# A change to a kernel

A Trainium2 kernel in raw Bass for eight cores. Each change is traced through the code before it is run; then its result is given, and at the end why.

## The inputs

From the reference program:

~~~python
kernel_name = 'mk_recurrent_d1_jaxref_4096_84cf19'
def setup_inputs(seed: int = 0):
    np.random.seed(seed)
    _w = jnp.asarray
    def _L0_attn_setup():
        import math
        import jax, jax.numpy as jnp
        import numpy as np
        NUM_HEADS = 32
        HIDDEN = 4096
        HEAD_DIM = HIDDEN // NUM_HEADS
        NEG_INF = -1e+30
        def _alibi_slopes(n: int) -> jnp.ndarray:
            cp2 = 2 ** math.floor(math.log2(n))
            base = 2.0 ** (-2.0 ** (-(math.log2(cp2) - 3)))
            slopes = base ** np.arange(1, cp2 + 1, dtype=np.float64)
            if cp2 != n:
                extra_base = 2.0 ** (-2.0 ** (-(math.log2(2 * cp2) - 3)))
                rem = min(cp2, n - cp2)
                extra = extra_base ** np.arange(1, 1 + 2 * rem, 2, dtype=np.float64)
                slopes = np.concatenate([slopes, extra])
            return jnp.asarray(slopes, dtype=jnp.float32)
        key = jax.random.key(seed)
        k1, k2, k3 = jax.random.split(key, 3)
        B, S = (2, 2048)
        hidden_states = jax.random.normal(k1, (B, S, HIDDEN), dtype=jnp.float32)
        Wqkv = jax.random.normal(k2, (HIDDEN, NUM_HEADS * HEAD_DIM + 2 * HEAD_DIM), dtype=jnp.float32) * 0.02
        Wo = jax.random.normal(k3, (HIDDEN, HIDDEN), dtype=jnp.float32) * 0.02
        return {'hidden_states': hidden_states, 'Wqkv': Wqkv, 'Wo': Wo}
    _L0_attn_in = _L0_attn_setup()
    def _L0_ffn_setup():
        import jax, jax.numpy as jnp
        import numpy as np
        HIDDEN = 4096
        INTER = 11008
        SPARSITY = 0.5
        def _ternary_weight(key, out_dim, in_dim, sparsity):
            k_mask, k_sign = jax.random.split(key)
            nonzero = jax.random.bernoulli(k_mask, 1.0 - sparsity, (out_dim, in_dim))
            sign = jnp.where(jax.random.bernoulli(k_sign, 0.5, (out_dim, in_dim)), 1.0, -1.0)
            return (nonzero * sign).astype(jnp.float32)
        key = jax.random.key(seed)
        kx, kg, ku, kd, ksg, ksu, ksd = jax.random.split(key, 7)
        x = jax.random.normal(kx, (4, 2048, HIDDEN), dtype=jnp.float32)
        Wg = _ternary_weight(kg, INTER, HIDDEN, SPARSITY)
        Wu = _ternary_weight(ku, INTER, HIDDEN, SPARSITY)
        Wd = _ternary_weight(kd, HIDDEN, INTER, SPARSITY)
        ag = jax.random.uniform(ksg, (INTER,), dtype=jnp.float32, minval=0.5, maxval=1.5) / np.sqrt(HIDDEN)
        au = jax.random.uniform(ksu, (INTER,), dtype=jnp.float32, minval=0.5, maxval=1.5) / np.sqrt(HIDDEN)
        ad = jax.random.uniform(ksd, (HIDDEN,), dtype=jnp.float32, minval=0.5, maxval=1.5) / np.sqrt(INTER)
        return {'x': x, 'Wg': Wg, 'Wu': Wu, 'Wd': Wd, 'ag': ag, 'au': au, 'ad': ad}
    _L0_ffn_in = _L0_ffn_setup()
    _d = {
        "L0_attn_hidden_states": _L0_attn_in["hidden_states"],
        "L0_attn_Wqkv": _L0_attn_in["Wqkv"],
        "L0_attn_Wo": _L0_attn_in["Wo"],
        "L0_ffn_Wg": _L0_ffn_in["Wg"],
        "L0_ffn_Wu": _L0_ffn_in["Wu"],
        "L0_ffn_Wd": _L0_ffn_in["Wd"],
        "L0_ffn_ag": _L0_ffn_in["ag"],
        "L0_ffn_au": _L0_ffn_in["au"],
        "L0_ffn_ad": _L0_ffn_in["ad"],
    }
    _x0 = _d["L0_attn_hidden_states"]
    _d["L0_attn_hidden_states"] = jax.random.normal(jax.random.fold_in(jax.random.key(seed), 1), (2, 4096, 4096), dtype=_x0.dtype)
    del _x0
    return _d
~~~

## The kernel

This version passes the check below.

~~~python
import math
from contextlib import ExitStack
import numpy as np
import concourse.bass as bass
import concourse.mybir as mybir
from concourse.bass_utils import run_bass_kernel_spmd
F32 = mybir.dt.float32
BF16 = mybir.dt.bfloat16
AF = mybir.ActivationFunctionType
ALU = mybir.AluOpType
AX = mybir.AxisListType
B, S, HID, NH, DH, INTER = 2, 4096, 4096, 32, 128, 11008
HC = HID // 128
IC = INTER // 128
NBLK = S // 128
OWN = 32
TQ = NBLK * OWN
OTH = 128 - OWN
SCALE = 1.0 / math.sqrt(DH)
EPS = 1e-5
NEG = -1e30
NU = 2 * NH
SLOTS = 32
LAG = 4
RING = 4
TAIL = 5
FIRST = 12
LNM = 14
def _alibi_slopes(n=NH):
    cp2 = 2 ** math.floor(math.log2(n))
    base = 2.0 ** (-(2.0 ** (-(math.log2(cp2) - 3))))
    slopes = base ** np.arange(1, cp2 + 1, dtype=np.float64)
    if cp2 != n:
        extra_base = 2.0 ** (-(2.0 ** (-(math.log2(2 * cp2) - 3))))
        rem = min(cp2, n - cp2)
        extra = extra_base ** np.arange(1, 1 + 2 * rem, 2, dtype=np.float64)
        slopes = np.concatenate([slopes, extra])
    return slopes.astype(np.float64)
SLOPES = _alibi_slopes()
NCH = (16, 32)
def width(half, c):
    return 512 - 32 * (c - 16 * half) if c >= 16 * half else 512
UOFF = ([], [])
UTOT = []
for _h in (0, 1):
    _o = 0
    for _c in range(NCH[_h]):
        UOFF[_h].append(_o)
        _o += width(_h, _c)
    UTOT.append(_o)
def cum(n):
    return 48 * (n // 2) + 16 * (n % 2)
def slot_chunk(n, t):
    if n < 0 or n >= NU:
        return None
    if n % 2 == 1:
        return t
    return t // 2 if t % 2 == 0 else None
M = {}
_c = 16512
def _put(name, nbytes):
    global _c
    M[name] = _c
    _c = (_c + nbytes + 31) // 32 * 32
_put("ones_bf", 256); _put("I_bf", 256); _put("idf", 512)
_put("ag_t", 344); _put("au_t", 344); _put("ad_t", 128)
_put("kpos", 128); _put("skp", 256); _put("mask", 128)
_put("bst", 384); _put("mv", 16); _put("varp", 8); _put("lcol", 8); _put("rstd", 8)
_put("mx", 16); _put("mhi", 8); _put("mlo", 8)
assert _c <= 19840, _c
M["xn"] = 19840
M["ktsb"] = 85376
M["vk"] = 93568
M["u0"] = 101760
M["u1"] = 119168
M["acc"] = 169344
M["mb"] = 173440
M["qt"] = 177536
M["rz"] = 181632
M["at"] = 183680
M["wring"] = 185728
M["sgs"] = 218496
M["hst"] = 222592
M["xtile"] = 101760
M["xntok"] = 134528
M["vT"] = 142720
M["wkv"] = 150912
M["xcv"] = 167296
assert M["xcv"] + 16384 <= M["at"]
M["atT"] = 101760
M["wo"] = 167296
M["sst"] = 183680
M["hA"] = 19840
M["hB"] = 191872
M["hC"] = 101760
M["wd"] = 159104
M["gE"] = 181632
M["sE"] = 183680
M["xE"] = 187776
assert M["xE"] + 4096 <= 191872 and M["hB"] + 18 * 2048 <= 229344
WDP = ((0, 22), (22, 44), (44, 65), (65, 86))
HLOADS = [("hA", 0, 10), ("hA", 10, 20), ("hA", 20, 30), ("hA", 30, 40),
          ("hB", 40, 49), ("hB", 49, 58),
          ("hC", 58, 67), ("hC", 67, 76), ("hC", 76, 86)]
S_BK = (4, 5)
PV_BK, RS_BK = 6, 7
def main_items():
    ffn = [(kind, ic) for ic in range(IC) for kind in ("g", "u")]
    items, done = ffn[:FIRST] + [("q", 0)], FIRST
    start = 32 * (FIRST + 1)
    total = 32 * (len(ffn) + NH - TAIL) - start
    for h in range(1, NH):
        at = start + total * (2 * h - 1) // (NU + 1)
        upto = (at // 32 - 1 - h) // 2 * 2
        items += ffn[done:upto] + [("q", h)]
        done = upto
    return items + ffn[done:]
ITEMS = main_items()
NPAIR = 32 * len(ITEMS)
def other_runs(x):
    runs, o = [], 256 * x
    while o < 256 * (x + 1):
        blk, r = o // OTH, o % OTH
        n = min(OTH - r, 256 * (x + 1) - o)
        whole = (256 * (x + 1) - o) // OTH
        if r == 0 and whole > 1:
            runs.append((o - 256 * x, whole * OTH, blk, 0, whole))
            o += whole * OTH
        else:
            runs.append((o - 256 * x, n, blk, r, 1))
            o += n
    return runs
def x_buf(i):
    return i % 3 if i < 8 else i % 2
def x_turn(i):
    return sum(x_buf(j) == x_buf(i) for j in range(i + 1))
def x_after(i):
    return next((j for j in range(i + 1, 32) if x_buf(j) == x_buf(i)), None)
def schedule():
    ev = []
    pos, released = 64, 0
    def main(upto):
        nonlocal pos
        if upto > pos:
            ev.append(("m", pos, upto))
            pos = upto
    def release():
        nonlocal released
        while released < pos // 32:
            ev.append(("rel", released))
            released += 1
    for i in range(8):
        ev.append(("ln", i))
        ev.append(("nm", i))
        if i >= 4:
            ev.append(("mh", (i - 4) // 2, 0, 16 * (i % 2), 16 * (i % 2) + 16))
        for g in range(8):
            ev.append(("tr", i, g))
        if i in (3, 7):
            ev.append(("kv", i // 4))
    ev.append(("mh", 0, 1, 0, 32))
    ev.append(("mh", 1, 1, 0, 32))
    for i in range(8, 32):
        ev.append(("ln", i))
        ev.append(("nm", i))
        release()
        for g in range(8):
            ev.append(("tr", i, g))
            main(pos + (1 if g < 7 else LNM - 7))
        if i % 2 == 1:
            ev.append(("kv", 2 + (i - 8) // 2))
    for q in range(8):
        ev.append(("vt", q))
        main(pos + 1)
    main(32 * (FIRST + 1))
    release()
    bound = 12
    start = pos
    total = NPAIR - start - 32 * TAIL
    for n in range(NU + 1):
        base = start + total * n // (NU + 1)
        share = start + total * (n + 1) // (NU + 1) - base - bound
        load = []
        for t in range(SLOTS):
            w = 300
            for m in (n - 1, n):
                c = slot_chunk(m, t)
                w += 0 if c is None else width(m % 2, c)
            load.append(w)
        acc = 0
        for t in range(SLOTS):
            ev.append(("pair", n, t))
            release()
            acc += load[t]
            main(base + share * acc // sum(load))
        main(base + share + 8)
        ev.append(("top", n))
        release()
        main(base + share + bound)
        ev.append(("spread", n))
    while pos < NPAIR:
        main(min(NPAIR, (pos // 32 + 1) * 32))
        release()
    return ev
def build_nc():
    nc = bass.Bass("TRN2", target_bir_lowering=False)
    def din(name, shape):
        return nc.dram_tensor(name, shape, F32, kind="ExternalInput").ap()
    x_own = din("x_own", [TQ, HID])
    x_oth = din("x_oth", [S - TQ, HID])
    x_ownT = din("x_ownT", [HC, 128, TQ])
    wq4 = din("wq4", [NH, 128, HC, 128])
    wkv4 = din("wkv4", [2, 128, HC, 128])
    wg4 = din("wg4", [IC, 128, HC, 128])
    wu4 = din("wu4", [IC, 128, HC, 128])
    wd4 = din("wd4", [HC, 128, IC, 128])
    wo4 = din("wo4", [HC, 128, NH, 128])
    agd = din("agd", [128, IC])
    aud = din("aud", [128, IC])
    addv = din("addv", [128, HC])
    kposd = din("kposd", [128, NBLK])
    maskd = din("maskd", [128, OWN])
    ident = din("ident", [128, 128])
    outT = nc.dram_tensor("outT", [HC, 128, TQ], F32, kind="ExternalOutput").ap()
    h_d = nc.dram_tensor("h_d", [IC, 128, TQ], BF16, kind="Internal").ap()
    at_d = nc.dram_tensor("at_d", [NH, 128, TQ], BF16, kind="Internal").ap()
    s_d = nc.dram_tensor("s_d", [HC, 128, TQ], F32, kind="Internal").ap()
    def sb(name, shape, dt, at=None, off=0):
        return nc.alloc_sbuf_tensor_at(name, shape, dt, offset=M[at or name] + off).ap()
    ones_bf = sb("ones_bf", [128, 128], BF16)
    I_bf = sb("I_bf", [128, 128], BF16)
    idf = sb("idf", [128, 128], F32)
    ag_t = sb("ag_t", [128, IC], F32)
    au_t = sb("au_t", [128, IC], F32)
    ad_t = sb("ad_t", [128, HC], F32)
    kpos = sb("kpos", [128, NBLK], F32)
    skp = sb("skp", [128, 2, NBLK], F32)
    mask = sb("mask", [128, OWN], F32)
    bst = sb("bst", [128, 2, 48], F32)
    mv = sb("mv", [128, 2, 2], F32)
    varp = sb("varp", [128, 2, 1], F32)
    lcol = sb("lcol", [128, 2, 1], F32)
    rstd = sb("rstd", [128, 2, 1], F32)
    mx = sb("mx", [128, 4], F32)
    mhi = sb("mhi", [128, 4], BF16)
    mlo = sb("mlo", [128, 4], BF16)
    xn = sb("xn", [128, HC, TQ], BF16)
    ktsb = sb("ktsb", [128, S], BF16)
    vk = sb("vk", [128, NBLK, 128], BF16)
    ub = [sb("u0", [128, UTOT[0]], F32), sb("u1", [128, UTOT[1]], F32)]
    pb = [sb("p0", [128, 2 * UTOT[0]], BF16, at="u0"),
          sb("p1", [128, 2 * UTOT[1]], BF16, at="u1")]
    acc = sb("acc", [128, 2, 512], F32)
    mb = sb("mb", [128, 2, 512], F32)
    qt = sb("qt", [128, 2, TQ], BF16)
    rz = sb("rz", [128, 512], F32)
    at = sb("at", [128, 2, 512], BF16)
    wring = sb("wring", [128, RING, HC, 128], BF16)
    sgs = sb("sgs", [128, 2, 512], F32)
    hst = sb("hst", [128, 2, TQ], BF16)
    xtile = [sb(f"xtile{i}", [128, HID], F32, at="xtile", off=i * 16384) for i in (0, 1)]
    xtile.append(sb("xtile2", [128, HID], F32, at="xcv"))
    xntok = sb("xntok", [128, HID], BF16)
    vT = sb("vT", [128, S], BF16)
    wkv = sb("wkv", [128, 2, HC, 128], BF16)
    xcv = sb("xcv", [128, HC, 256], BF16)
    atT = sb("atT", [128, NH, TQ], BF16)
    wo = sb("wo", [128, 2, HC, 128], BF16)
    sst = sb("sst", [128, 2, TQ], F32)
    hreg = {"hA": (sb("hA", [128, 40, TQ], BF16), 0),
            "hB": (sb("hB", [128, 18, TQ], BF16), 40),
            "hC": (sb("hC", [128, 28, TQ], BF16), 58)}
    wd = sb("wd", [128, 4, 22, 128], BF16)
    gE = sb("gE", [128, 512], F32)
    sE = sb("sE", [128, 2, 512], F32)
    xE = sb("xE", [128, 2, 512], F32)
    def hview(ic, half):
        reg = "hA" if ic < 40 else "hB" if ic < 58 else "hC"
        t, o = hreg[reg]
        return t[:, ic - o, 512 * half:512 * half + 512]
    ktv = ktsb.rearrange("d (j r) -> d j r", r=128)
    vTv = vT.rearrange("d (j r) -> d j r", r=128)
    P = nc.alloc_psum_tensor("P", [128, 8, 512], F32).ap()
    est = ExitStack()
    SM = {}
    names = ["c0", "c1", "c2", "c3", "c4", "c5", "c6", "c7", "ones",
             "x0", "x1", "x2", "bs", "mvs", "stat", "ln", "rstd", "xn", "trp", "trev", "wkv", "kv",
             "kve", "vtp", "vte",
             "qt", "skp", "s", "u", "mk", "ac", "acc", "tm", "mxr", "mh", "mx",
             "mbp", "mbe", "w", "p", "pv", "rs", "rz", "at", "atd0", "atd1",
             "w0", "w1", "w2", "w3", "fm", "sil", "h", "hd0", "hd1",
             "atl", "wo0", "wo1", "om", "oa", "ob", "sd0", "sd1",
             "wd0", "wd1", "wd2", "wd3", "ea", "dm", "gE", "gs", "o", "sl0", "sl1",
             "xl0", "xl1", "out0", "out1"]
    names += [f"hl{j}" for j in range(len(HLOADS))]
    for s_ in names:
        SM[s_] = est.enter_context(nc.semaphore("s_" + s_))
    sched = schedule()
    with nc.Block() as block:
        @block.sync
        def _(q):
            consts = ((idf, ident), (ag_t, agd), (au_t, aud), (ad_t, addv), (kpos, kposd),
                      (mask, maskd))
            for j, (dst, src) in enumerate(consts):
                q.dma_start(dst[:], src[:, :]).then_inc(SM[f"c{j}"], 16)
            def x_load(i):
                src = (x_own[i * 128:(i + 1) * 128, :] if i < 8
                       else x_oth[(i - 8) * 128:(i - 7) * 128, :])
                q.dma_start(xtile[x_buf(i)][:], src).then_inc(SM[f"x{x_buf(i)}"], 16)
            def at_store(m):
                q.wait_ge(SM["at"], m + 1)
                q.dma_start(at_d[m // 2, :, 512 * (m % 2):512 * (m % 2) + 512], at[:, m % 2, :]
                            ).then_inc(SM[f"atd{m % 2}"], 16)
                if m == NU - 1:
                    q.wait_ge(SM["atd0"], 16 * NH)
                    q.wait_ge(SM["atd1"], 16 * NH)
                    q.wait_ge(SM["pv"], cum(NU))
                    q.wait_ge(SM["rs"], NU)
                    for j in range(8):
                        q.dma_start(atT[:, 4 * j:4 * j + 4, :],
                                    at_d[4 * j:4 * j + 4, :, :].rearrange("h d t -> d h t")
                                    ).then_inc(SM["atl"], 16)
            def h_store(ic):
                q.wait_ge(SM["h"], ic + 1)
                q.dma_start(h_d[ic, :, :], hst[:, ic % 2, :]).then_inc(SM[f"hd{ic % 2}"], 16)
            x_load(0)
            x_load(1)
            x_load(2)
            for ev in sched:
                if ev[0] == "nm" and x_after(ev[1]) is not None:
                    q.wait_ge(SM["xn"], ev[1] + 1)
                    x_load(x_after(ev[1]))
                elif ev[0] == "spread" and ev[1] >= 1:
                    at_store(ev[1] - 1)
                elif ev[0] == "rel" and ITEMS[ev[1]][0] == "u":
                    h_store(ITEMS[ev[1]][1])
            q.wait_ge(SM["hd0"], 16 * 43)
            q.wait_ge(SM["hd1"], 16 * 43)
            q.wait_ge(SM["fm"], len(ITEMS))
            for j, (reg, lo, hi) in enumerate(HLOADS[:6]):
                t, o = hreg[reg]
                q.dma_start(t[:, lo - o:hi - o, :],
                            h_d[lo:hi, :, :].rearrange("c p t -> p c t")
                            ).then_inc(SM[f"hl{j}"], 16)
            for oc in range(HC):
                q.wait_ge(SM["oa"], oc + 1)
                q.wait_ge(SM["ob"], oc + 1)
                q.dma_start(s_d[oc, :, :], sst[:, oc % 2, :]).then_inc(SM[f"sd{oc % 2}"], 16)
            for j, (reg, lo, hi) in enumerate(HLOADS):
                if j >= 6:
                    t, o = hreg[reg]
                    q.dma_start(t[:, lo - o:hi - o, :],
                                h_d[lo:hi, :, :].rearrange("c p t -> p c t")
                                ).then_inc(SM[f"hl{j}"], 16)
            q.wait_ge(SM["sd0"], 16 * 16)
            q.wait_ge(SM["sd1"], 16 * 16)
            for e in range(2 * HC + 2):
                if e >= 2:
                    oc, half = (e - 2) // 2, e % 2
                    q.wait_ge(SM["o"], e - 1)
                    q.dma_start(outT[oc, :, 512 * half:512 * half + 512], xE[:, half, :]
                                ).then_inc(SM[f"out{half}"], 16)
                if e < 2 * HC:
                    oc, half = e // 2, e % 2
                    q.dma_start(sE[:, half, :], s_d[oc, :, 512 * half:512 * half + 512]
                                ).then_inc(SM[f"sl{half}"], 16)
                    if e >= 2:
                        q.wait_ge(SM[f"out{half}"], 16 * oc)
                    q.dma_start(xE[:, half, :], x_ownT[oc, :, 512 * half:512 * half + 512]
                                ).then_inc(SM[f"xl{half}"], 16)
            q.wait_ge(SM["out0"], 16 * HC)
            q.wait_ge(SM["out1"], 16 * HC)
        @block.gpsimd
        def _(g):
            g.dma_start(I_bf[:], ident[:, :]).then_inc(SM["c6"], 16)
            g.wait_ge(SM["x1"], 16)
            for f in range(2):
                g.dma_start(wkv[:, f, :, :], wkv4[f, :, :, :]).then_inc(SM["wkv"], 16)
            for k, (kind, idx) in enumerate(ITEMS):
                if k >= RING:
                    g.wait_ge(SM["fm"], k - RING + 1)
                src = {"q": wq4, "g": wg4, "u": wu4}[kind][idx, :, :, :]
                g.dma_start(wring[:, k % RING, :, :], src).then_inc(SM[f"w{k % RING}"], 16)
            g.wait_ge(SM["at"], NU)
            for oc in range(HC):
                if oc >= 2:
                    g.wait_ge(SM["om"], oc - 1)
                g.dma_start(wo[:, oc % 2, :, :], wo4[oc, :, :, :]
                            ).then_inc(SM[f"wo{oc % 2}"], 16)
            g.wait_ge(SM["om"], HC)
            for oc in range(HC):
                for pc, (lo, hi) in enumerate(WDP):
                    if oc >= 1:
                        g.wait_ge(SM["dm"], 4 * (oc - 1) + pc + 1)
                    g.dma_start(wd[:, pc, 0:hi - lo, :], wd4[oc, :, lo:hi, :]
                                ).then_inc(SM[f"wd{pc}"], 16)
        @block.tensor
        def _(t):
            t.wait_ge(SM["c6"], 16)
            t.wait_ge(SM["c0"], 16)
            t.wait_ge(SM["ones"], 1)
            def tr(i, g):
                k = 8 * i + g
                t.wait_ge(SM["xn"], i + 1)
                if k >= 2:
                    t.wait_ge(SM["trev"], k - 1)
                for c in range(4):
                    cc = 4 * g + c
                    ins = t.matmul(P[:, S_BK[k % 2], c * 128:(c + 1) * 128],
                                   xntok[:, cc * 128:(cc + 1) * 128], I_bf[:],
                                   start=True, stop=True)
                ins.then_inc(SM["trp"], 1)
            def kv(x):
                t.wait_ge(SM["wkv"], 32)
                t.wait_ge(SM["trev"], 32 * (x + 1) if x < 2 else 64 + 16 * (x - 1))
                if x >= 1:
                    t.wait_ge(SM["kve"], 2 * x)
                for f in range(2):
                    for cc in range(HC):
                        if x < 2:
                            out = P[:, (PV_BK, RS_BK)[f], :]
                            rhs = xn[:, cc, 512 * x:512 * x + 512]
                        else:
                            out = P[:, (PV_BK, RS_BK)[f], 0:256]
                            rhs = xcv[:, cc, :]
                        ins = t.matmul(out, wkv[:, f, cc, :], rhs,
                                       start=(cc == 0), stop=(cc == HC - 1))
                    ins.then_inc(SM["kv"], 1)
            def vt(q):
                t.wait_ge(SM["kve"], 28)
                if q >= 2:
                    t.wait_ge(SM["vte"], q - 1)
                else:
                    t.wait_ge(SM["trev"], 256)
                for c in range(4):
                    j = 4 * q + c
                    ins = t.matmul(P[:, S_BK[q % 2], c * 128:(c + 1) * 128],
                                   vT[:, j * 128:(j + 1) * 128], I_bf[:], start=True, stop=True)
                ins.then_inc(SM["vtp"], 1)
            def main_half(k, half, lo, hi):
                if lo == 0:
                    t.wait_ge(SM[f"w{k % RING}"], 16)
                    t.wait_ge(SM["trev"], 32 * (half + 1))
                for cc in range(lo, hi):
                    ins = t.matmul(P[:, 2 * k + half, :], wring[:, k, cc, :],
                                   xn[:, cc, 512 * half:512 * half + 512],
                                   start=(cc == 0), stop=(cc == HC - 1))
                if half == 1 and hi == HC:
                    ins.then_inc(SM["fm"], 1)
            def main(lo, hi):
                for p in range(lo, hi):
                    k, cc = p // 32, p % 32
                    st = 2 * (k % 2)
                    if cc == 0:
                        t.wait_ge(SM[f"w{k % RING}"], 16 * (k // RING + 1))
                        if k >= 2:
                            kind, idx = ITEMS[k - 2]
                            t.wait_ge(SM[{"q": "qt", "g": "sil", "u": "h"}[kind]], idx + 1)
                    for half in range(2):
                        ins = t.matmul(P[:, st + half, :], wring[:, k % RING, cc, :],
                                       xn[:, cc, 512 * half:512 * half + 512],
                                       start=(cc == 0), stop=(cc == HC - 1))
                    if cc == HC - 1:
                        ins.then_inc(SM["fm"], 1)
            def score(n, c):
                h, half = n // 2, n % 2
                k = cum(n) + c
                N = width(half, c)
                if c == 0:
                    t.wait_ge(SM["qt"], h + 1)
                    if n == 0:
                        t.wait_ge(SM["vte"], 8)
                    else:
                        t.wait_ge(SM["mxr"], n)
                elif c == 1 and n >= 1:
                    t.wait_ge(SM["mbe"], n)
                if k >= 2:
                    t.wait_ge(SM["u"], k - 1)
                t.matmul(P[:, S_BK[k % 2], 0:N], ktsb[:, c * 128:(c + 1) * 128],
                         qt[:, h % 2, 512 * half + 512 - N:512 * half + 512],
                         start=True, stop=True).then_inc(SM["s"], 1)
            def weigh(n, c):
                half = n % 2
                k = cum(n) + c
                N = width(half, c)
                first, last_c = c == 0, c == NCH[half] - 1
                t.wait_ge(SM["p"], k + 1)
                if first and n >= 1:
                    t.wait_ge(SM["at"], n)
                pr = pb[half][:, 2 * UOFF[half][c]:2 * UOFF[half][c] + N]
                t.matmul(P[:, PV_BK, 512 - N:512], vk[:, c, :], pr, start=first, stop=last_c
                         ).then_inc(SM["pv"], 1)
            def row_sums(n):
                half = n % 2
                if n >= 1:
                    t.wait_ge(SM["rz"], n)
                for c in range(NCH[half]):
                    N = width(half, c)
                    o = 2 * UOFF[half][c]
                    ins = t.matmul(P[:, RS_BK, 512 - N:512], ones_bf[:], pb[half][:, o:o + N],
                                   start=(c == 0), stop=(c == NCH[half] - 1))
                ins.then_inc(SM["rs"], 1)
            def top(n):
                t.wait_ge(SM["acc"], n + 1)
                t.wait_ge(SM["u"], cum(n + 1))
                for b in range(4):
                    ins = t.transpose(P[:, S_BK[0], b * 128:(b + 1) * 128],
                                      acc[:, n % 2, b * 128:(b + 1) * 128], idf[:])
                ins.then_inc(SM["tm"], 1)
            def spread(n):
                t.wait_ge(SM["mx"], n + 1)
                for b in range(4):
                    o = P[:, S_BK[1], b * 128:(b + 1) * 128]
                    t.matmul(o, mhi[:, b:b + 1].to_broadcast([128, 128]), I_bf[:],
                             start=True, stop=False)
                    ins = t.matmul(o, mlo[:, b:b + 1].to_broadcast([128, 128]), I_bf[:],
                                   start=False, stop=True)
                ins.then_inc(SM["mbp"], 1)
            def pair(n, s_):
                c = slot_chunk(n, s_)
                if c is not None:
                    score(n, c)
                if n >= 1 and s_ >= LAG:
                    c = slot_chunk(n - 1, s_ - LAG)
                    if c is not None:
                        weigh(n - 1, c)
            def flush(n):
                for s_ in range(SLOTS - LAG, SLOTS):
                    c = slot_chunk(n, s_)
                    if c is not None:
                        weigh(n, c)
            for ev in sched:
                if ev[0] == "tr":
                    tr(ev[1], ev[2])
                elif ev[0] == "kv":
                    kv(ev[1])
                elif ev[0] == "vt":
                    vt(ev[1])
                elif ev[0] == "mh":
                    main_half(*ev[1:])
                elif ev[0] == "m":
                    main(ev[1], ev[2])
                elif ev[0] == "pair":
                    pair(ev[1], ev[2])
                elif ev[0] == "top":
                    if ev[1] < NU:
                        top(ev[1])
                    if ev[1] >= 1:
                        flush(ev[1] - 1)
                        row_sums(ev[1] - 1)
                elif ev[0] == "spread" and ev[1] < NU:
                    spread(ev[1])
            t.wait_ge(SM["atl"], 16 * 8)
            t.wait_ge(SM["h"], IC)
            t.wait_ge(SM["sil"], IC)
            for oc in range(HC):
                t.wait_ge(SM[f"wo{oc % 2}"], 16 * (oc // 2 + 1))
                if oc >= 4:
                    t.wait_ge(SM["oa"], oc - 3)
                    t.wait_ge(SM["ob"], oc - 3)
                for cc in range(NH):
                    for half in range(2):
                        ins = t.matmul(P[:, (2 * oc + half) % 8, :], wo[:, oc % 2, cc, :],
                                       atT[:, cc, 512 * half:512 * half + 512],
                                       start=(cc == 0), stop=(cc == NH - 1))
                ins.then_inc(SM["om"], 1)
            t.wait_ge(SM["oa"], HC)
            t.wait_ge(SM["ob"], HC)
            first_ic = {lo: j for j, (_, lo, _) in enumerate(HLOADS)}
            for oc in range(HC):
                if oc >= 4:
                    t.wait_ge(SM["gE"], 2 * oc - 6)
                for pc, (lo, hi) in enumerate(WDP):
                    t.wait_ge(SM[f"wd{pc}"], 16 * (oc + 1))
                    for ic in range(lo, hi):
                        if oc == 0 and ic in first_ic:
                            t.wait_ge(SM[f"hl{first_ic[ic]}"], 16)
                        for half in range(2):
                            ins = t.matmul(P[:, 2 * (oc % 4) + half, :], wd[:, pc, ic - lo, :],
                                           hview(ic, half), start=(ic == 0), stop=(ic == IC - 1))
                            if ic == IC - 1 and half == 0:
                                ins.then_inc(SM["ea"], 1)
                    ins.then_inc(SM["dm"], 1)
        @block.vector
        def _(v):
            v.memset(ones_bf[:], 1.0).then_inc(SM["ones"], 1)
            v.wait_ge(SM["c4"], 16)
            v.wait_ge(SM["c5"], 16)
            nmk = [0]
            nac = [0]
            def ln(i):
                v.wait_ge(SM[f"x{x_buf(i)}"], 16 * x_turn(i))
                for j in range(8):
                    ins = v.bn_stats(bst[:, i % 2, j * 6:(j + 1) * 6],
                                     xtile[x_buf(i)][:, j * 512:(j + 1) * 512])
                ins.then_inc(SM["bs"], 1)
                v.wait_ge(SM["bs"], i + 1)
                v.bn_aggr(mv[:, i % 2, :], bst[:, i % 2, :]).then_inc(SM["mvs"], 1)
                v.wait_ge(SM["mvs"], i + 1)
                v.tensor_scalar_add(varp[:, i % 2, :], mv[:, i % 2, 1:2], EPS
                                    ).then_inc(SM["stat"], 1)
            def nm(i):
                v.wait_ge(SM["rstd"], i + 1)
                if i >= 1:
                    v.wait_ge(SM["trp"], 8 * i)
                v.tensor_scalar(xntok[:], xtile[x_buf(i)][:], mv[:, i % 2, 0:1],
                                rstd[:, i % 2, 0:1], ALU.subtract, ALU.mult
                                ).then_inc(SM["xn"], 1)
            def head_bias(h):
                v.tensor_scalar(skp[:, h % 2, :], kpos[:], float(SLOPES[h]), None, ALU.mult
                                ).then_inc(SM["skp"], 1)
            def shift(n, c):
                half = n % 2
                N = width(half, c)
                o = UOFF[half][c]
                if c == 0:
                    v.wait_ge(SM["mbe"], n + 1)
                    v.wait_ge(SM["ac"], cum(n + 1))
                v.tensor_tensor(ub[half][:, o:o + N], ub[half][:, o:o + N],
                                mb[:, n % 2, 512 - N:512], ALU.subtract).then_inc(SM["w"], 1)
            def greatest(n, c):
                half = n % 2
                N = width(half, c)
                o = UOFF[half][c]
                v.wait_ge(SM["u"], cum(n) + c + 1)
                if c >= 16 * half:
                    v.tensor_tensor(ub[half][:, o:o + OWN], ub[half][:, o:o + OWN], mask[:],
                                    ALU.add).then_inc(SM["mk"], 1)
                    nmk[0] += 1
                    v.wait_ge(SM["mk"], nmk[0])
                if c == 0:
                    if n >= 2:
                        v.wait_ge(SM["tm"], n - 1)
                    ins = v.tensor_copy(acc[:, n % 2, :], ub[half][:, o:o + N])
                else:
                    v.wait_ge(SM["ac"], nac[0])
                    ins = v.tensor_tensor(acc[:, n % 2, 512 - N:512],
                                          acc[:, n % 2, 512 - N:512], ub[half][:, o:o + N],
                                          ALU.max)
                ins.then_inc(SM["ac"], 1)
                nac[0] += 1
                if c == NCH[half] - 1:
                    v.wait_ge(SM["ac"], nac[0])
                    v.nop().then_inc(SM["acc"], 1)
            def pair(n, s_):
                if n < NU and s_ == 0 and n % 2 == 0 and n // 2 + 1 < NH:
                    head_bias(n // 2 + 1)
                if n >= 1:
                    c = slot_chunk(n - 1, s_)
                    if c is not None:
                        shift(n - 1, c)
                c = slot_chunk(n, s_)
                if c is not None:
                    greatest(n, c)
            def top(n):
                v.wait_ge(SM["tm"], n + 1)
                if n >= 1:
                    v.wait_ge(SM["mbp"], n)
                v.tensor_reduce(mx[:], P[:, S_BK[0], :].rearrange("p (b k) -> p b k", k=128),
                                AX.X, ALU.max).then_inc(SM["mxr"], 1)
                v.wait_ge(SM["mxr"], n + 1)
                v.tensor_copy(mhi[:], mx[:]).then_inc(SM["mh"], 1)
                v.wait_ge(SM["mh"], n + 1)
                v.tensor_tensor(mlo[:], mx[:], mhi[:], ALU.subtract).then_inc(SM["mx"], 1)
            def norm(m):
                v.wait_ge(SM["rs"], m + 1)
                v.reciprocal(rz[:], P[:, RS_BK, :]).then_inc(SM["rz"], 1)
                v.wait_ge(SM["rz"], m + 1)
                v.wait_ge(SM["pv"], cum(m + 1))
                if m >= 2:
                    v.wait_ge(SM[f"atd{m % 2}"], 16 * (m // 2))
                v.tensor_tensor(at[:, m % 2, :], P[:, PV_BK, :], rz[:], ALU.mult
                                ).then_inc(SM["at"], 1)
            def ffn(k, ic):
                st = 2 * (k % 2)
                v.wait_ge(SM["fm"], k + 1)
                v.wait_ge(SM["sil"], ic + 1)
                if ic >= 2:
                    v.wait_ge(SM[f"hd{ic % 2}"], 16 * (ic // 2))
                v.scalar_tensor_tensor(hst[:, ic % 2, :].rearrange("p (b k) -> p b k", k=512),
                                       P[:, st:st + 2, :], au_t[:, ic:ic + 1],
                                       sgs[:, :, :], ALU.mult, ALU.mult
                                       ).then_inc(SM["h"], 1)
            v.wait_ge(SM["c2"], 16)
            head_bias(0)
            for ev in sched:
                if ev[0] == "ln":
                    ln(ev[1])
                elif ev[0] == "nm":
                    nm(ev[1])
                elif ev[0] == "pair":
                    pair(ev[1], ev[2])
                elif ev[0] == "top":
                    if ev[1] < NU:
                        top(ev[1])
                    if ev[1] >= 1:
                        norm(ev[1] - 1)
                elif ev[0] == "rel" and ITEMS[ev[1]][0] == "u":
                    ffn(ev[1], ITEMS[ev[1]][1])
            for oc in range(HC):
                v.wait_ge(SM["om"], oc + 1)
                if oc >= 2:
                    v.wait_ge(SM[f"sd{oc % 2}"], 16 * (oc // 2))
                v.tensor_copy(sst[:, oc % 2, 512:1024], P[:, (2 * oc + 1) % 8, :]
                              ).then_inc(SM["ob"], 1)
            for e in range(2 * HC):
                oc, half = e // 2, e % 2
                v.wait_ge(SM["gE"], e + 1)
                v.wait_ge(SM[f"sl{half}"], 16 * (oc + 1))
                v.tensor_tensor(sE[:, half, :], gE[:], sE[:, half, :], ALU.mult
                                ).then_inc(SM["gs"], 1)
                v.wait_ge(SM["gs"], e + 1)
                v.wait_ge(SM[f"xl{half}"], 16 * (oc + 1))
                v.tensor_tensor(xE[:, half, :], xE[:, half, :], sE[:, half, :], ALU.add
                                ).then_inc(SM["o"], 1)
        @block.scalar
        def _(s):
            s.wait_ge(SM["c1"], 16)
            s.wait_ge(SM["c3"], 16)
            def ln(i):
                s.wait_ge(SM["stat"], i + 1)
                s.activation(lcol[:, i % 2, :], varp[:, i % 2, :], AF.Ln).then_inc(SM["ln"], 1)
                s.wait_ge(SM["ln"], i + 1)
                if i >= 2:
                    s.wait_ge(SM["xn"], i - 1)
                s.activation(rstd[:, i % 2, :], lcol[:, i % 2, :], AF.Exp, scale=-0.5
                             ).then_inc(SM["rstd"], 1)
            def tr(i, g):
                k = 8 * i + g
                s.wait_ge(SM["trp"], k + 1)
                if i < 8:
                    dst = xn[:, 4 * g:4 * g + 4, i * 128:(i + 1) * 128]
                else:
                    x = (i - 8) // 2
                    if x >= 1 and i % 2 == 0 and g == 0:
                        s.wait_ge(SM["kv"], 2 * (x + 2))
                    dst = xcv[:, 4 * g:4 * g + 4, 128 * (i % 2):128 * (i % 2) + 128]
                s.activation(dst, P[:, S_BK[k % 2], :].rearrange("p (c t) -> p c t", t=128),
                             AF.Copy).then_inc(SM["trev"], 1)
            def kv(x):
                for f, dst in ((0, ktv), (1, vTv)):
                    s.wait_ge(SM["kv"], 2 * x + f + 1)
                    bk = (PV_BK, RS_BK)[f]
                    if x < 2:
                        d = dst[:, 16 * x:16 * x + 16, 0:OWN]
                        src = P[:, bk, :].rearrange("d (j r) -> d j r", r=OWN)
                        ins = s.activation(d, src, AF.Copy)
                    else:
                        for first, n, blk, r, nb in other_runs(x - 2):
                            d = dst[:, blk:blk + nb, OWN + r:OWN + r + n // nb]
                            src = P[:, bk, first:first + n].rearrange("d (j r) -> d j r", j=nb)
                            ins = s.activation(d, src, AF.Copy)
                    ins.then_inc(SM["kve"], 1)
            def vt(q):
                s.wait_ge(SM["vtp"], q + 1)
                s.activation(vk[:, 4 * q:4 * q + 4, :],
                             P[:, S_BK[q % 2], :].rearrange("p (c d) -> p c d", d=128),
                             AF.Copy).then_inc(SM["vte"], 1)
            def qt_out(k, h):
                s.wait_ge(SM["fm"], k + 1)
                if h >= 2:
                    s.wait_ge(SM["s"], 48 * (h - 1))
                s.activation(qt[:, h % 2, :].rearrange("p (b k) -> p b k", k=512),
                             P[:, 2 * (k % 2):2 * (k % 2) + 2, :], AF.Copy,
                             scale=SCALE).then_inc(SM["qt"], 1)
            def biased(n, c):
                h, half = n // 2, n % 2
                k = cum(n) + c
                N = width(half, c)
                o = UOFF[half][c]
                s.wait_ge(SM["s"], k + 1)
                if c == 0:
                    s.wait_ge(SM["skp"], h + 1)
                if n >= 2:
                    s.wait_ge(SM["pv"], cum(n - 2) + c + 1)
                    if c == 0:
                        s.wait_ge(SM["rs"], n - 1)
                s.activation(ub[half][:, o:o + N], P[:, S_BK[k % 2], 0:N], AF.Identity,
                             bias=skp[:, h % 2, c:c + 1]).then_inc(SM["u"], 1)
            def expo(n, c):
                half = n % 2
                N = width(half, c)
                o = UOFF[half][c]
                s.wait_ge(SM["w"], cum(n) + c + 1)
                s.activation(pb[half][:, 2 * o:2 * o + N], ub[half][:, o:o + N], AF.Exp
                             ).then_inc(SM["p"], 1)
            def pair(n, s_):
                c = slot_chunk(n, s_)
                if c is not None:
                    biased(n, c)
                if n >= 1:
                    c = slot_chunk(n - 1, s_)
                    if c is not None:
                        expo(n - 1, c)
            def spread(n):
                s.wait_ge(SM["mbp"], n + 1)
                s.activation(mb[:, n % 2, :], P[:, S_BK[1], :], AF.Copy).then_inc(SM["mbe"], 1)
            def ffn(k, ic):
                st = 2 * (k % 2)
                s.wait_ge(SM["fm"], k + 1)
                if ic >= 1:
                    s.wait_ge(SM["h"], ic)
                s.activation(sgs[:, :, :], P[:, st:st + 2, :], AF.Silu,
                             scale=ag_t[:, ic:ic + 1]).then_inc(SM["sil"], 1)
            for ev in sched:
                if ev[0] == "ln":
                    ln(ev[1])
                elif ev[0] == "tr":
                    tr(ev[1], ev[2])
                elif ev[0] == "kv":
                    kv(ev[1])
                elif ev[0] == "vt":
                    vt(ev[1])
                elif ev[0] == "pair":
                    pair(ev[1], ev[2])
                elif ev[0] == "spread" and ev[1] < NU:
                    spread(ev[1])
                elif ev[0] == "rel" and ITEMS[ev[1]][0] == "q":
                    qt_out(ev[1], ITEMS[ev[1]][1])
                elif ev[0] == "rel" and ITEMS[ev[1]][0] == "g":
                    ffn(ev[1], ITEMS[ev[1]][1])
            for oc in range(HC):
                s.wait_ge(SM["om"], oc + 1)
                if oc >= 2:
                    s.wait_ge(SM[f"sd{oc % 2}"], 16 * (oc // 2))
                s.activation(sst[:, oc % 2, 0:512], P[:, (2 * oc) % 8, :], AF.Copy
                             ).then_inc(SM["oa"], 1)
            for e in range(2 * HC):
                oc, half = e // 2, e % 2
                if half == 0:
                    s.wait_ge(SM["ea"], oc + 1)
                else:
                    s.wait_ge(SM["dm"], 4 * oc + 4)
                if e >= 1:
                    s.wait_ge(SM["gs"], e)
                else:
                    s.wait_ge(SM["sd0"], 16 * 16)
                    s.wait_ge(SM["sd1"], 16 * 16)
                s.activation(gE[:], P[:, 2 * (oc % 4) + half, :], AF.Silu,
                             scale=ad_t[:, oc:oc + 1]).then_inc(SM["gE"], 1)
    est.close()
    return nc
def _rows(c):
    b, p = c // 4, c % 4
    blk = 128 * np.arange(NBLK)[:, None]
    own = blk + OWN * p + np.arange(OWN)[None, :]
    rest = np.concatenate([np.arange(OWN * p), np.arange(OWN * (p + 1), 128)])
    return b, own.reshape(-1), (blk + rest[None, :]).reshape(-1)
def _stage(inputs):
    x = np.asarray(inputs["L0_attn_hidden_states"])
    Wqkv = np.asarray(inputs["L0_attn_Wqkv"])
    Wo = np.asarray(inputs["L0_attn_Wo"])
    Wg = np.asarray(inputs["L0_ffn_Wg"])
    Wu = np.asarray(inputs["L0_ffn_Wu"])
    Wd = np.asarray(inputs["L0_ffn_Wd"])
    def lay(a):
        return np.ascontiguousarray(a)
    shared = {
        "wq4": lay(Wqkv[:, :HID].reshape(HC, 128, NH, 128).transpose(2, 1, 0, 3)),
        "wkv4": lay(Wqkv[:, HID:].reshape(HC, 128, 2, 128).transpose(2, 1, 0, 3)),
        "wg4": lay(Wg.reshape(IC, 128, HC, 128).transpose(0, 3, 2, 1)),
        "wu4": lay(Wu.reshape(IC, 128, HC, 128).transpose(0, 3, 2, 1)),
        "wd4": lay(Wd.reshape(HC, 128, IC, 128).transpose(0, 3, 2, 1)),
        "wo4": lay(Wo.reshape(NH, 128, HC, 128).transpose(2, 1, 0, 3)),
        "agd": lay(np.asarray(inputs["L0_ffn_ag"]).reshape(IC, 128).T),
        "aud": lay(np.asarray(inputs["L0_ffn_au"]).reshape(IC, 128).T),
        "addv": lay(np.asarray(inputs["L0_ffn_ad"]).reshape(HC, 128).T),
        "ident": np.eye(128, dtype=np.float32),
    }
    in_maps = []
    for c in range(8):
        b, own, oth = _rows(c)
        keys = np.concatenate([own.reshape(NBLK, OWN), oth.reshape(NBLK, OTH)], axis=1)
        qpos = own.reshape(NBLK, OWN)[0]
        xo = x[b][own]
        in_maps.append({
            "x_own": lay(xo), "x_oth": lay(x[b][oth]),
            "x_ownT": lay(xo.T.reshape(HC, 128, TQ)),
            "kposd": lay(keys.T.astype(np.float32)),
            "maskd": lay(np.where(keys[0][:, None] > qpos[None, :], np.float32(NEG),
                                  np.float32(0.0)).astype(np.float32)),
            **shared,
        })
    return in_maps
def _unstage(c, oT):
    b, own, _ = _rows(c)
    return oT.reshape(HID, TQ).T, b, own
def kernel(**inputs):
    in_maps = _stage(inputs)
    nc = build_nc()
    res = run_bass_kernel_spmd(nc, in_maps, core_ids=list(range(8)))
    y = np.empty((B, S, HID), np.float32)
    for c in range(8):
        rows, b, own = _unstage(c, res.results[c]["outT"])
        y[b, own] = rows
    return y
~~~

## The check

Each version is built for the chip and then run in the instruction-level simulator with its race detector on. The run must end, and the outputs must be finite and agree with the reference within bounds. A version can fail by a data race, a semaphore race, a deadlock, NaN or inf, wrong values, a read of memory that it has not written, or a refusal by the build. The simulator fills memory that was never written with NaN and refuses most reads of bytes that still belong to an earlier tile.

## Change 1, to the kernel above

~~~diff
--- before.py
+++ after.py
@@ -138,7 +138,7 @@
     return next((j for j in range(i + 1, 32) if x_buf(j) == x_buf(i)), None)
 def schedule():
     ev = []
-    pos, released = 64, 0
+    pos, released, pending = 0, 0, []
     def main(upto):
         nonlocal pos
         if upto > pos:
@@ -146,27 +146,36 @@
             pos = upto
     def release():
         nonlocal released
+        if pending:
+            ev.append(("gate", pending.pop()))
         while released < pos // 32:
+            if ITEMS[released][0] == "u" and pending:
+                ev.append(("gate", pending.pop()))
             ev.append(("rel", released))
+            if ITEMS[released][0] == "g":
+                pending.append(released)
             released += 1
+    def turn(i, pairs, last):
+        for g in range(8):
+            if g == 7 and i + 1 < 32:
+                ev.append(("ln", i + 1))
+            ev.append(("tr", i, g))
+            release()
+            main(pos + (pairs if g < 7 else last))
+    ev.append(("ln", 0))
     for i in range(8):
-        ev.append(("ln", i))
         ev.append(("nm", i))
         if i >= 4:
             ev.append(("mh", (i - 4) // 2, 0, 16 * (i % 2), 16 * (i % 2) + 16))
-        for g in range(8):
-            ev.append(("tr", i, g))
+        turn(i, 0, 0)
         if i in (3, 7):
             ev.append(("kv", i // 4))
     ev.append(("mh", 0, 1, 0, 32))
     ev.append(("mh", 1, 1, 0, 32))
+    pos = 64
     for i in range(8, 32):
-        ev.append(("ln", i))
         ev.append(("nm", i))
-        release()
-        for g in range(8):
-            ev.append(("tr", i, g))
-            main(pos + (1 if g < 7 else LNM - 7))
+        turn(i, 1, LNM - 7)
         if i % 2 == 1:
             ev.append(("kv", 2 + (i - 8) // 2))
     for q in range(8):
@@ -201,6 +210,7 @@
     while pos < NPAIR:
         main(min(NPAIR, (pos // 32 + 1) * 32))
         release()
+    release()
     return ev
 def build_nc():
     nc = bass.Bass("TRN2", target_bir_lowering=False)
@@ -288,7 +298,7 @@
              "kve", "vtp", "vte",
              "qt", "skp", "s", "u", "mk", "ac", "acc", "tm", "mxr", "mh", "mx",
              "mbp", "mbe", "w", "p", "pv", "rs", "rz", "at", "atd0", "atd1",
-             "w0", "w1", "w2", "w3", "fm", "sil", "h", "hd0", "hd1",
+             "w0", "w1", "w2", "w3", "fm", "sil", "gg", "cs", "h", "hd0", "hd1",
              "atl", "wo0", "wo1", "om", "oa", "ob", "sd0", "sd1",
              "wd0", "wd1", "wd2", "wd3", "ea", "dm", "gE", "gs", "o", "sl0", "sl1",
              "xl0", "xl1", "out0", "out1"]
@@ -377,7 +387,11 @@
             for f in range(2):
                 g.dma_start(wkv[:, f, :, :], wkv4[f, :, :, :]).then_inc(SM["wkv"], 16)
             for k, (kind, idx) in enumerate(ITEMS):
-                if k >= RING:
+                if k == 0:
+                    g.wait_ge(SM["x0"], 32)
+                elif k == 2:
+                    g.wait_ge(SM["x0"], 48)
+                elif k >= RING:
                     g.wait_ge(SM["fm"], k - RING + 1)
                 src = {"q": wq4, "g": wg4, "u": wu4}[kind][idx, :, :, :]
                 g.dma_start(wring[:, k % RING, :, :], src).then_inc(SM[f"w{k % RING}"], 16)
@@ -455,7 +469,7 @@
                         t.wait_ge(SM[f"w{k % RING}"], 16 * (k // RING + 1))
                         if k >= 2:
                             kind, idx = ITEMS[k - 2]
-                            t.wait_ge(SM[{"q": "qt", "g": "sil", "u": "h"}[kind]], idx + 1)
+                            t.wait_ge(SM[{"q": "qt", "g": "gg", "u": "h"}[kind]], idx + 1)
                     for half in range(2):
                         ins = t.matmul(P[:, st + half, :], wring[:, k % RING, cc, :],
                                        xn[:, cc, 512 * half:512 * half + 512],
@@ -552,7 +566,7 @@
                     spread(ev[1])
             t.wait_ge(SM["atl"], 16 * 8)
             t.wait_ge(SM["h"], IC)
-            t.wait_ge(SM["sil"], IC)
+            t.wait_ge(SM["gg"], IC)
             for oc in range(HC):
                 t.wait_ge(SM[f"wo{oc % 2}"], 16 * (oc // 2 + 1))
                 if oc >= 4:
@@ -671,17 +685,27 @@
                     v.wait_ge(SM[f"atd{m % 2}"], 16 * (m // 2))
                 v.tensor_tensor(at[:, m % 2, :], P[:, PV_BK, :], rz[:], ALU.mult
                                 ).then_inc(SM["at"], 1)
+            def gate(k, ic):
+                st = 2 * (k % 2)
+                v.wait_ge(SM["sil"], ic + 1)
+                v.scalar_tensor_tensor(sgs[:, :, :], sgs[:, :, :], 1.0, P[:, st:st + 2, :],
+                                       ALU.add, ALU.mult).then_inc(SM["gg"], 1)
             def ffn(k, ic):
                 st = 2 * (k % 2)
                 v.wait_ge(SM["fm"], k + 1)
-                v.wait_ge(SM["sil"], ic + 1)
+                v.wait_ge(SM["gg"], ic + 1)
                 if ic >= 2:
                     v.wait_ge(SM[f"hd{ic % 2}"], 16 * (ic // 2))
                 v.scalar_tensor_tensor(hst[:, ic % 2, :].rearrange("p (b k) -> p b k", k=512),
                                        P[:, st:st + 2, :], au_t[:, ic:ic + 1],
                                        sgs[:, :, :], ALU.mult, ALU.mult
                                        ).then_inc(SM["h"], 1)
+            v.wait_ge(SM["c1"], 16)
             v.wait_ge(SM["c2"], 16)
+            v.tensor_scalar(ag_t[:], ag_t[:], 0.5, None, ALU.mult).then_inc(SM["cs"], 1)
+            v.wait_ge(SM["cs"], 1)
+            v.tensor_tensor(au_t[:], au_t[:], ag_t[:], ALU.mult).then_inc(SM["cs"], 1)
+            v.wait_ge(SM["cs"], 2)
             head_bias(0)
             for ev in sched:
                 if ev[0] == "ln":
@@ -695,6 +719,8 @@
                         top(ev[1])
                     if ev[1] >= 1:
                         norm(ev[1] - 1)
+                elif ev[0] == "gate":
+                    gate(ev[1], ITEMS[ev[1]][1])
                 elif ev[0] == "rel" and ITEMS[ev[1]][0] == "u":
                     ffn(ev[1], ITEMS[ev[1]][1])
             for oc in range(HC):
@@ -715,7 +741,7 @@
                                 ).then_inc(SM["o"], 1)
         @block.scalar
         def _(s):
-            s.wait_ge(SM["c1"], 16)
+            s.wait_ge(SM["cs"], 2)
             s.wait_ge(SM["c3"], 16)
             def ln(i):
                 s.wait_ge(SM["stat"], i + 1)
@@ -800,7 +826,7 @@
                 s.wait_ge(SM["fm"], k + 1)
                 if ic >= 1:
                     s.wait_ge(SM["h"], ic)
-                s.activation(sgs[:, :, :], P[:, st:st + 2, :], AF.Silu,
+                s.activation(sgs[:, :, :], P[:, st:st + 2, :], AF.Tanh,
                              scale=ag_t[:, ic:ic + 1]).then_inc(SM["sil"], 1)
             for ev in sched:
                 if ev[0] == "ln":
~~~

### Trace

**Step 1. The diff, hunk by hunk.**
- `schedule()`: `pos` starts at 0 and is set to 64 before tile 8. `release()` emits new `gate` events through `pending`. `turn` places `ln(i+1)` before `tr(i,7)` and calls `release()` after every `tr`. A last `release()` is added.
- Semaphores `gg` and `cs` are added.
- gpsimd: items 0 and 2 wait for `x0` at 32 and 48.
- tensor: the bank reuse wait after a "g" item, and the wait before the Wo phase, become `gg`.
- vector: a new `gate` (in place on `sgs`, reading PSUM), `ffn` waits `gg`, and `ag_t` and `au_t` are rescaled.
- scalar: waits `cs` 2 instead of `c1`; Silu becomes Tanh.

**Step 2. Is the algebra the same?** `ag_t` becomes ag/2 and `au_t` becomes au·ag/2. Tanh gives t = tanh(ag·G/2). `gate` gives (t+1)·G. `ffn` gives U·au·(ag/2)·(t+1)·G. Since silu(z) = z/2·(1+tanh(z/2)), this equals silu(ag·G)·au·U. The final `gE` Silu uses `ad_t`, which is untouched. The arguments are of order one, so the 1+t cancellation is mild, and `sgs` is F32.

**Step 3. The pending list.** `ITEMS` begins with 12 FFN items, then a q; each `upto` is even, so every "g" is followed directly by its "u". Can a "u" be released before its gate? `if ITEMS[released][0] == "u" and pending` emits the gate first when both fall in one call. Otherwise the head of the next call emits it. `pending` therefore holds at most one entry. The last item is a "u", so the list is empty at the end and the added final call emits nothing.

**Step 4. First trips of the schedule.** In tiles 0 to 7 `pos` is 0 and `main(pos + 0)` emits nothing. The four `mh` groups do items 0 and 1 and raise `fm` to 2. Then `pos = 64`. In `turn(8)`: `tr(8,0)`, then `rel 0`, `gate 0`, `rel 1`, then pair 64, the start of item 2. The tensor engine waits there for `gg` ≥ 1. The vector engine reaches `gate 0` after `nm(8)`; it needs `sil` 1, which scalar gives after `tr(8,0)` and `fm` 1. All of these lie earlier in the event order.

**Step 5. Can item k start before the gate of k-2 in event order?** Tiles 8 to 31 give 14 pairs each, with a release before every step, so the gate follows the completion of its item within at most 7 pairs or so, and k starts 32 pairs later. After tile 31 `pos` is 64+336 = 400, then 408 after the `vt` steps, then 416. Item 12 starts at 384, during tile 30, and needs item 10, which ended at 352. In the attention units, total is 6528-416-160 = 5952, about 91 pairs a unit and 2 or 3 a slot on average, with a release per slot. In the tail, the loop gives m(k), rel k, m(k+1), gate k, rel k+1, m(k+2). The gate stands before m(k+2), even there. Every such wait points backwards, so no cycle forms here.

**Step 6. Does moving `ln(i+1)` ahead of `tr(i,7)` lock anything?** Scalar waits `stat` i+2 before it evacuates `tr(i,7)`. Vector's `ln(i+1)` follows `nm(i)`, which needs `rstd` i+1 and `trp` 8i. The last transpose of tile i-1 waits `trev` 8i-2, and scalar has done 8i-1 by its `ln(i)`. The x tile i+1 is loaded at `nm` of an earlier tile on its buffer (tile 8 after 6, tile 9 after 7), which is at most i-1. The chain is met.

**Step 7. Buffers of the moved `ln`.** Vector still runs ln, nm, ln, nm. `varp[(i+1)%2]` is rewritten after `nm(i-1)`, which waited for `rstd` i and so for the scalar Ln that read it. `rstd[(i+1)%2]` is written by scalar after `s.wait_ge(SM["xn"], i - 1)` taken at index i+1, so after `nm(i-1)` read it. Both halves are safe.

**Step 8. gpsimd waits.** Buffer 0 loads tiles 0, 3, 6, 8 first. `x0` 32 means tile 3 landed, 48 means tile 6. Could increments of a later load fill an earlier count? Tile 6 is loaded only after `nm(3)`, whose `ln(3)` waited for 32; tile 8 only after `nm(6)`. So the counts are unambiguous. Could the delayed weights starve what they wait for? `mh` of item 0 comes before the turn of tile 4; tile 3 needs `nm(0)` and tile 6 needs `nm(3)`, both earlier. Item 1 loads right after item 0, and items 2 and 3 before the first `main`.

**Step 9. Races on `sgs` and PSUM.** Tanh on `sgs` waits `h` ic, after the previous `ffn` read it. `gate` waits `sil`, `ffn` waits `gg` on its own engine; the Trainium skill's Vector page says the pipeline drain alone does not make such a read safe, and this semaphore supplies the order. Scalar's and vector's reads of the same two banks would be a collision, per the skill's PSUM page, if concurrent; `v.wait_ge(SM["sil"], ic + 1)` separates them. The tensor engine's next write to these banks, k+2, waits `gg`, which follows `sil`. Item k+1 is in the other two banks. In the Wo phase `gg` IC and `h` IC cover all four banks.

**Step 10. Is `gate` legal?** in0 is `sgs` in SBUF, in1 is PSUM [128,2,512], the output is SBUF, the scalar is the immediate 1.0. Only one tensor input comes from PSUM, as the PSUM page requires. The in-place access is element for element, same address.

**Step 11. Constants.** Vector waits `c1` and `c2`, halves `ag_t`, waits `cs` 1, rescales `au_t`, waits `cs` 2. Scalar's first use of `ag_t` follows `cs` 2, so it inherits `c1`. No other engine reads either. Two more semaphores keep the list near a hundred, below the 256 on the core, of which some are reserved.

**Step 12. Other moved releases.** `rel` now also falls inside the tile turns. `sgs` (218496) and `hst` (222592) overlap neither the x tiles nor `xcv`. `qt`, which lies in `xcv`, is still first written by `rel 12` after pos 416, when scalar has already waited for the last `kv`. Sync's `h_store` waits on vector work earlier in the event order, and the `hd` waits in `ffn` are unchanged.

**Step 13. Weighing.** No step left a fault. The riskiest new access is the in-place `gate` on `sgs` with its PSUM read, closed by the `sil` wait before it and `gg` after it, on both the tensor and vector engines. The forecast is that the version passes.

Verdict before the run: it passes the check (chance of passing: 91 in 100).

### Result

The version passed the check. It also gave the right result on a Trainium2 chip.

## Why change 1 passed

A near version deadlocked:

~~~text
DeadlockException: Deadlock detected!
simulate(): machine quiescent with 5 timeline(s) still parked — deadlock:
  Core 0: ACT waits for PE, PE waits for ACT.
  Core 0: ACT is stuck at I-45220 (EventSemaphore, just before kernel.py:828): s_fm (Sem150) is 0 and must be >= 1. PE I-2253 (Matmult, kernel.py:458) would add 1, but comes 599 instructions after I-1654, where PE is stuck; 203 more instructions would add to it.
  Core 0: PE is stuck at I-1654 (EventSemaphore, just before kernel.py:422): s_trev (Sem119) is 1 and must be >= 2. ACT I-45223 (Activation, kernel.py:763) would add 1, but comes 3 instructions after I-45220, where ACT is stuck; 254 more instructions would add to it.
[cut]
~~~

From that version to this one:

~~~diff
--- before.py
+++ after.py
@@ -139,5 +139,5 @@
 def schedule():
     ev = []
-    pos, released, pending = 64, 0, []
+    pos, released, pending = 0, 0, []
     def main(upto):
         nonlocal pos
@@ -173,4 +173,5 @@
     ev.append(("mh", 0, 1, 0, 32))
     ev.append(("mh", 1, 1, 0, 32))
+    pos = 64
     for i in range(8, 32):
         ev.append(("nm", i))
~~~

The change puts `release()` inside `turn`, so tiles 0 to 7 now reach it; in the kernel before, it was first called at tile 8. A release must not name an item whose last matmul comes later in the event order if PE, before it reaches that matmul, waits for work behind the release. `while released < pos // 32` decides that. With `pos` 0 through tiles 0 to 7 the loop is empty. `pos = 64` is set only after the `mh` events, which finish items 0 and 1, so `rel 0`, `gate 0` and `rel 1` first appear after `tr(8,0)`.

The near version started `pos` at 64. Its first `release()`, after `tr(0,0)`, emitted `rel 0`. On ACT this puts `s.wait_ge(SM["fm"], k + 1)` with k = 0 directly behind one evacuation, which matches `s_trev` at 1 and `s_fm` at 0. PE stands at `tr(0,3)`: k = 3 waits `trev` 2. The first `fm` increment is in `main_half`, 599 instructions further on PE; the next `trev` increment is the evacuation of `tr(0,1)`, 3 instructions behind ACT's wait. Each engine runs its queue in program order, so neither moves. The rule comes from the code and the message.

The trace in hindsight. Step 4 decided it: "In tiles 0 to 7 `pos` is 0", then `pos = 64`, then `rel 0`, `gate 0` and `rel 1` after `tr(8,0)`. It names `main` as emitting nothing there; the same `pos` also empties the loop in `release()`, which the step leaves unsaid.

Recounted: 64 + 24·14 = 400, then 408 and 416; 204 items give 6528 pairs and 6528 − 416 − 160 = 5952. The message's 1 + 203 `fm` increments agree with 204 items.



The result settles the doubts on the moved `ln`, the `x0` waits and the in-place `gate`, in the simulator; the chip run also gave the right result.

To carry over. When a schedule generator's release call is moved into earlier phases, check that the counter it tests does not yet claim work whose matmuls come later in the event order, since an engine's in-order queue then blocks on them.
